# A change to a kernel

A Trainium2 kernel in raw Bass. Each change is traced through the code before it is run; then its result is given, and at the end why.

## The inputs

From the reference program:

~~~python
kernel_name = 'mk_vit_tower_postln_d1_tok_img1024_r4_1daa1b'
~~~

The reference program's inputs, by name, type and shape:

~~~text
x: float32 [32, 256, 64, 2]
L0_tok_log_dt: float32 [256]
L0_tok_inv_A_real: float32 [256, 64]
L0_tok_A_imag: float32 [256, 64]
L0_tok_B_ri: float32 [256, 64, 2]
L0_attn_time_decay: float32 [256]
L0_attn_time_first: float32 [256]
L0_attn_W_tm: float32 [256, 768]
L0_attn_g1: float32 [256]
L0_attn_b1: float32 [256]
L0_attn_tmk: float32 [1, 1, 256]
L0_attn_tmv: float32 [1, 1, 256]
L0_attn_tmr: float32 [1, 1, 256]
L0_attn_W_cm: float32 [256, 1024]
L0_attn_W_cp: float32 [1024, 256]
L0_attn_g2: float32 [256]
L0_attn_b2: float32 [256]
L0_attn_cmk: float32 [1, 1, 256]
L0_attn_cmr: float32 [1, 1, 256]
L0_ffn_w1_w: float32 [1024, 256]
L0_ffn_w1_s: float32 [1024]
L0_ffn_w2_w: float32 [1024, 256]
L0_ffn_w2_s: float32 [1024]
L0_ffn_h1_w: float32 [1024, 1024]
L0_ffn_h1_s: float32 [1024]
L0_ffn_h2_w: float32 [1024, 1024]
L0_ffn_h2_s: float32 [1024]
L0_ffn_w3_w: float32 [256, 1024]
L0_ffn_w3_s: float32 [256]
~~~

## The kernel

This version passes the check below. Parts that the changes do not touch are left out, as marked.

~~~python
from contextlib import ExitStack
import concourse.bass as bass
from concourse import mybir
F32 = mybir.dt.float32
I32 = mybir.dt.int32
F32R = mybir.dt.float32r
ALU = mybir.AluOpType
ACT = mybir.ActivationFunctionType
P = 128
NB = 32
T = 256
C = 256
NS = 64
F = 1024
NT = 8
# ... lines 16 to 18 left out
FT = F // P
LN = CT * NB
# ... lines 21 to 23 left out
QG = 32
HX = QC * 2 * 16
R16 = 16
# ... lines 27 to 29 left out
SIGMOID, LN_EXP, GELU, SILU = 2, 6, 10, 18
SPLIT = 12
PIECE = 1024
NPIECE = 22
RING = 4
# ... lines 35 to 37 left out
for _name, _n in (("w", CT), ("u", CT), ("tmk", CT), ("tmv", CT), ("tmr", CT), ("g1", CT), ("b1", CT),
                  ("g2", CT), ("b2", CT), ("cmk", CT), ("cmr", CT), ("s1", FT), ("s2", FT), ("sh1", FT),
                  ("sh2", FT), ("s3", CT)):
    COLS[_name] = (sum(n for _, n in COLS.values()), _n)
NCOL = sum(n for _, n in COLS.values())
class Line:
    def __init__(self, sem, steps):
        self.sem, self.steps, self.at = sem, steps, 0
    def step(self, name):
        assert self.steps[self.at] == name, (self.steps[self.at], name)
        self.at = (self.at + 1) % len(self.steps)
        return self.sem, 1
    def value(self, name, n):
        return len(self.steps) * n + self.steps.index(name) + 1
def after(eng, line, name, n):
    if not (isinstance(n, int) and n < 0):
        eng.wait_ge(line.sem, line.value(name, n))
def build(nc, c_in, log_dt, a_re, a_im, b_ri, par, w_tm, w_cs, w1, w2, h1, h2, w3, out, tpq, wlo):
    ctx = ExitStack()
    with ctx:
        def sb(name, shape, dt=F32, stack=ctx):
            return stack.enter_context(nc.sbuf_tensor(name, shape, dt))
        def sem(name):
            return ctx.enter_context(nc.semaphore(name))
# ... lines 62 to 64 left out
        W_h1 = sb("W_h1", [P, FT, F], F32R)
        W_h2 = sb("W_h2", [P, FT, F], F32R)
        W_3 = sb("W_3", [P, FT, C], F32R)
# ... lines 68 to 77 left out
        pq = sb("pq", [P, 2, QC, 2, R16])
        cbt = sb("cbt", [P, 2, QC, 2, NB])
        bd = sb("bd", [P, QC, 2, 2 * NB])
        Vr = sb("Vr", [P, QC, C])
        Vi = sb("Vi", [P, QC, C])
        Vt = sb("Vt", [P, 2, C])
# ... lines 84 to 89 stand in the diff
        xpc = sb("xpc", [P, CT, TOK])
        kk = sb("kk", [P, 2, 2, TOK])
        hres = sb("hres", [P, 2, CT, TOK])
        hx = sb("hx", [P, 2, CT, TOK], F32R)
        ha = sb("ha", [P, 3, 2, TOK], F32R)
# ... lines 95 to 98 left out
        flag = sb("flag", [P, NPIECE + 2])
        flag_i = sb("flag_i", [P, 1], I32)
        lo_w = sb("lo_w", [P, C], F32R)
        staging = ExitStack()
        st = sb("st", [P, RING, PIECE], stack=staging)
        staging.close()
        hb = sb("hb", [P, 2, FT, TOK], F32R)
        setup = ExitStack()
        EX = sb("EX", [P, 2, QP], stack=setup)
        EN = sb("EN", [P, 2, QP], stack=setup)
        EQ = sb("EQ", [P, 2, QP], stack=setup)
        EI = sb("EI", [P, 2, QP], I32, stack=setup)
# ... lines 111 to 117 stand in the diff
        rw = sb("rw", [P, LN, W9])
        mw = sb("mw", [P, LN, W9])
        sw = sb("sw", [P, LN, W9])
        aw = sb("aw", [P, LN, W9])
        e1 = sb("e1", [P, 2, LN, W9])
        e2 = sb("e2", [P, 2, LN, W9])
        t3 = sb("t3", [P, LN, W9])
        bank = [ctx.enter_context(nc.psum_tensor(f"bank{i}", [P, 512], F32)) for i in range(8)]
        S_ST, S_CP, S_A, S_G = 4, 5, 6, 7
# ... lines 127 to 133 left out
        def cur(w):
            return w[..., 1:W9]
        def prv(w):
            return w[..., 0:NT]
        def half(w, h):
            return w[:, h * NB:(h + 1) * NB, :]
# ... lines 140 to 145 left out
        def grid(v):
            return v.rearrange("p q (a b) -> p q a b", b=R16)
        def power(q0, ri, s, n=2):
            v = pq[:, ri, q0:q0 + n, s]
            return (v.unsqueeze(3) if s else v.unsqueeze(2)).broadcast_to([P, n, R16, R16])
# ... lines 151 to 157 left out
        lnA = t3[:].rearrange("p l t -> p (l t)")
        hs1, rs1 = lnA[:, 0:TOK], lnA[:, TOK:2 * TOK]
        sq1 = e2[:, 1].rearrange("p l t -> p (l t)")[:, 0:CT * TOK].rearrange("p (c n) -> p c n", c=CT)
# ... lines 161 to 168 left out
        ld_p = [sem(f"ld_p{i}") for i in range(RING)]
        put_l = [sem(f"put_l{i}") for i in range(RING)]
        w_hi = sem("w_hi")
        w_lo = sem("w_lo")
        w_nz = sem("w_nz")
        fl_sum = sem("fl_sum")
        fl_set = sem("fl_set")
        lo_in = sem("lo_in")
        lo_used = sem("lo_used")
        put_t = sem("put_t")
        put_o = [sem("put_o0"), sem("put_o1")]
        su_vec = sem("su_vec")
        su_pool = sem("su_pool")
        su_act = sem("su_act")
# ... lines 183 to 195 stand in the diff
        b_act = Line(sem("b_act"), ["sq", "kp0", "kp1", "rp0", "rp1", "lnv", "rstd", "rr", "sq3", "lnv3", "rstd3"])
        b_vec = Line(sem("b_vec"), ["xc", "nt", "nv", "ny", "xn", "xg0", "xg1", "r0", "r1"]
                     + [s for i in range(4) for s in (f"k{2*i}", f"k{2*i+1}", f"q{i}")]
                     + ["rv", "x2", "xc3", "nt3", "nv3", "ny3", "h", "hi", "lo"])
        c_pool = Line(sem("c_pool"), [f"l{u}" for u in range(24)])
        c_pe = Line(sem("c_pe"), ["w0", "w1"] + [s for m in range(2, 8) for s in (f"w{m}", f"k{m-2}")] + ["k6", "k7"]
                    + ["h20", "h21", "h22", "y0", "y1", "y2", "h23"] + [f"y{m}" for m in range(3, 8)])
        c_act = Line(sem("c_act"), [f"s{m}" for m in range(8)] + [f"g1{m}" for m in range(8)]
                     + [f"g2{m}" for m in range(8)])
        c_vec = Line(sem("c_vec"), [s for m in range(8) for s in (f"g{m}", f"i{m}")] + [f"i{u}" for u in range(8, 24)]
                     + ["y0", "y1"])
        d_pool = Line(sem("d_pool"), ["sum", "sum_sq"])
        d_pe = Line(sem("d_pe"), ["mean", "var"])
        d_act = Line(sem("d_act"), ["sq", "lnv", "rstd"])
        d_vec = Line(sem("d_vec"), ["xc", "nt", "nv", "ny", "o"])
# ... lines 211 to 219 left out
        def has(stage, n):
            lag = "ABCD".index(stage)
            return not isinstance(n, int) or 0 <= n - lag < CH
        def more(n):
            return not isinstance(n, int) or n + 1 < CH
        def chunk(dram, n):
            return dram[bass.ds(n, 1)].rearrange("o p x -> (o p) x")
        pieces = []
        for j, (w, W) in enumerate(((w1, W_1), (w2, W_2))):
            for c in range(CT):
                pieces.append((w[:, c], W[:, c],
                               wlo[c:LO_H1:2, :, j * P:(j + 1) * P].rearrange("m p x -> p m x"), P))
        for c in range(FT):
            pieces.append((h1[:, c], W_h1[:, c],
                           wlo[LO_H1 + 4 * c:LO_H1 + 4 * c + 4].rearrange("m p x -> p m x"), C))
        for c in range(FT):
            pieces.append((h2[:, c], W_h2[:, c], wlo[LO_H2 + c:LO_W3:FT].rearrange("m p x -> p m x"), C))
        for j in range(2):
            s = slice(4 * j, 4 * j + 4)
# ... lines 239 to 244 stand in the diff
            if step[0] == "k":
                return [LO_H1 + 4 * int(step[1]) + i for i in range(4)]
            if step[0] == "h":
                return [LO_H2 + 8 * int(step[2]) + c for c in range(FT)]
            return [LO_W3 + int(step[1])]
        low_at, low_list = {}, []
        for step in c_pe.steps:
# ... lines 252 to 255 left out
        def _(eng):
# ... lines 257 to 260 left out
            eng.dma_start(aim[:], a_im).then_inc(ld_w, 16)
            eng.dma_start(bmode[:], b_ri).then_inc(ld_w, 16)
            eng.dma_start(cin[:].rearrange("p q r b -> p (q r b)"), c_in[CH - 1]).then_inc(ld_a, 16)
            eng.dma_start(W_tm[:], w_tm).then_inc(ld_tm, 16)
            for i, g in enumerate((3, 0, 1, 2)):
# ... lines 266 to 272 stand in the diff
                after(eng, g_vec, "vw1", n - 1)
                eng.dma_start(cin[:].rearrange("p q r b -> p (q r b)"), chunk(c_in, n)).then_inc(ld_a, 16)
                eng.dma_start(pq[:].rearrange("p r q s l -> p (r q s l)"), chunk(tpq, n)).then_inc(ld_a, 16)
            def load_s(n, i):
                if i >= 2:
                    after(eng, b_pe, f"cp{i - 2}", n)
# ... lines 279 to 284 stand in the diff
                        for j, b in enumerate(low_blocks(step)):
                            pos = low_at[step] + j
                            if not (isinstance(n, int) and NLO * n + pos == 0):
                                eng.wait_ge(lo_used, NLO * n + pos)
                            eng.dma_start(lo_w[:].bitcast(F32), wlo[b]).then_inc(lo_in, 16)
# ... lines 290 to 292 left out
            flag_reg = None
            def stages(n, p):
                nonlocal flag_reg
                if has("A", n) and more(n):
                    load_a(n + 1)
                if has("B", n):
# ... lines 299 to 308 stand in the diff
                    load_s(n - 1, 2)
                if has("C", n):
                    send_low(n - 2, flag_reg, ["h21"])
                if has("B", n):
# ... lines 313 to 316 left out
                if has("C", n):
                    send_low(n - 2, flag_reg, c_pe.steps[c_pe.steps.index("h22"):])
# ... lines 319 to 322 left out
        def _(eng):
# ... lines 324 to 339 left out
            for i in range(NPIECE):
                eng.wait_ge(w_hi, i + 1)
                eng.tensor_tensor(st[:, i % RING], st[:, i % RING], pieces[i][1], ALU.subtract).then_inc(w_lo, 1)
            eng.wait_ge(w_lo, NPIECE)
# ... lines 344 to 346 left out
            did(eng.tensor_tensor(bd[s, 0, 1, NB:], cbt[s, 1, 0, 0], cbt[s, 0, 0, 1], ALU.subtract))
            assert k == BD0_DONE
            def g_modes(n):
                bre = bmode[:, bass.ds(QC * n, QC), 0:1]
                bim = bmode[:, bass.ds(QC * n, QC), 1:2]
                if isinstance(n, int) and n == 0:
# ... lines 353 to 359 left out
                after(eng, a_pe, "tok1", n - 1)
                if isinstance(n, int) and n == 0:
                    eng.wait_ge(su_pe, 1)
                for t in range(2):
# ... lines 364 to 366 left out
                    eng.tensor_tensor(bd[s, :, 1, t * NB:(t + 1) * NB], cbt[s, 1, :, 0], cbt[s, 0, :, 1],
                                      ALU.subtract).then_inc(*g_pool.step(f"bd{2 * t + 1}"))
# ... lines 369 to 371 left out
            def g_re(n, g):
                after(eng, g_vec, f"vw{1 - g}", n - 1 + g)
                if g == 0:
                    after(eng, d_pool, "sum_sq", n - 4)
                if isinstance(n, int) and n == 0:
# ... lines 377 to 381 left out
            def a_sum(n, p):
                after(eng, a_act, "x", n)
                after(eng, a_vec, "y", n - 1)
                if isinstance(n, int) and n == 0:
                    eng.wait_ge(su_vec, A0_DONE)
                eng.tensor_tensor(win1(hs1), cur(half(xw[:, p], 0)), cur(half(xw[:, p], 1)),
                                  ALU.add).then_inc(*a_pool.step("sum"))
            def a_sum_sq(n, p):
# ... lines 390 to 395 stand in the diff
                    eng.wait_ge(su_vec, X1_FIXED)
                after(eng, b_vec, "h", n - 1)
                eng.tensor_tensor(win1(hsB), cur(half(x1w[:, p], 0)), cur(half(x1w[:, p], 1)),
                                  ALU.add).then_inc(*b_pool.step("sum"))
            def b_sum_sq(n, p):
                after(eng, b_act, "sq", n)
                after(eng, b_pe, "mean", n)
                eng.tensor_tensor(hsB, sqB[:, 0], sqB[:, 1], ALU.add).then_inc(*b_pool.step("sum_sq"))
            def b_xx(n, p):
                after(eng, b_vec, "lo", n - 1)
                eng.tensor_tensor(win(x2[:]), cur(xw[:, p]), cur(x1w[:, p]), ALU.add).then_inc(*b_pool.step("xx"))
# ... lines 407 to 414 left out
            def c_low(n, u):
                after(eng, c_vec, f"i{u}", n)
                eng.tensor_tensor(split_to(u, 1), gt[:, u % 2], split_to(u, 0), ALU.subtract).then_inc(*c_pool.step(f"l{u}"))
            def d_sum(n, p):
                after(eng, c_vec, "y1", n)
                after(eng, d_vec, "nv", n - 1)
                eng.tensor_tensor(hs4[:], hres[:, p, 0], hres[:, p, 1], ALU.add).then_inc(*d_pool.step("sum"))
            def d_sum_sq(n, p):
                after(eng, d_act, "sq", n)
                after(eng, d_pe, "mean", n)
                eng.tensor_tensor(hs4[:], sq4[:, 0], sq4[:, 1], ALU.add).then_inc(*d_pool.step("sum_sq"))
# ... lines 426 to 431 left out
            def lows(n, a, b):
                if has("C", n):
                    for u in range(a, b):
                        c_low(n - 2, u)
# ... lines 436 to 441 stand in the diff
                    a_sum(*a)
                if D:
                    d_sum(*d)
                if A and more(n):
# ... lines 446 to 448 left out
                if B:
# ... lines 450 to 453 left out
                if A:
                    a_sum_sq(*a)
                lows(n, 5, 8)
                if A and more(n):
# ... lines 458 to 463 stand in the diff
                    g_re(n + 1, 1)
                    g_im(n + 1, 1)
                lows(n, 16, 18)
                if B:
                    b_sum3(*b)
                lows(n, 18, 20)
                if B:
# ... lines 471 to 474 left out
        def _(eng):
# ... lines 476 to 479 left out
                ins.then_inc(su_act, 1)
            def tables(which):
                eng.add_instruction(mybir.InstLoadActFuncSet(
                    name=nc.get_next_instruction_name(), act_func_set_id=which,
# ... lines 484 to 499 stand in the diff
                if i + RING - 2 < NPIECE:
                    load_piece(i + RING - 2)
# ... lines 502 to 509 stand in the diff
                               bank[S_A][:, 0:2 * 2 * NB].rearrange("p (c t b) -> p c t b", c=2, t=2)[:, :, 1, :], ACT.Copy))
            assert k == X0_DONE
            eng.wait_ge(su_vec, XC0_DONE)
            did(eng.activation(sq1[:, :, 0:NB], xn[:, :, 0:NB], ACT.Square))
# ... lines 514 to 516 left out
            tables(LN_EXP)
# ... lines 518 to 524 left out
            def rstd(line, lnv, rst, n, dst, stat=S_ST):
                eng.activation(dst, bank[stat][:, TOK:2 * TOK], ACT.Ln, bias=eps_c[:, 0:1]).then_inc(*line.step(lnv))
                after(eng, line, lnv, n)
                eng.activation(dst, dst, ACT.Exp, scale=-0.5).then_inc(*line.step(rst))
            def a_x(n, p):
                after(eng, a_act, "rp1", n - 1)
                if isinstance(n, int) and n == 0:
                    eng.wait_ge(su_act, X0_DONE)
                eng.activation(xw[:, p, :, 0], xw[:, 1 - p, :, NT], ACT.Copy).then_inc(*a_act.step("x_slot"))
                after(eng, a_pe, "tok1", n)
                after(eng, b_pool, "xx", n - 2)
                src = bank[S_A][:].rearrange("p (c t b) -> p c t b", c=CT, b=NB)
                dst = cur(xw[:, p]).rearrange("p (c b) t -> p c t b", c=CT)
                eng.activation(dst, src, ACT.Copy).then_inc(*a_act.step("x"))
# ... lines 539 to 541 left out
            def a_prev(n, p):
                after(eng, a_act, "x", n)
                after(eng, a_vec, "ry", n - 1)
                if isinstance(n, int) and n == 0:
                    eng.wait_ge(su_vec, A0_DONE)
                for name, w, tm in (("kp", kw, "tmk"), ("vp", vw, "tmv"), ("rp", rw, "tmr")):
                    for h in range(CT):
                        eng.activation(cur(half(w[:], h)), prv(half(xw[:, p], h)), ACT.Copy,
                                       scale=one_minus(tm, h)).then_inc(*a_act.step(f"{name}{h}"))
            def a_rstd(n, p):
                tables(LN_EXP)
                after(eng, a_pe, "var", n)
                rstd(a_act, "lnv", "rstd", n, rs1)
# ... lines 555 to 561 stand in the diff
                after(eng, a_vec, "mx", n)
                eng.activation(cur(e1[:]), cur(e1[:]), ACT.Exp).then_inc(*a_act.step("ef1"))
                eng.activation(cur(e2[:]), cur(e2[:]), ACT.Exp, scale=-1.0).then_inc(*a_act.step("ef2"))
            def a_sig(n, p):
                after(eng, a_vec, "r1", n)
                eng.activation(cur(rw[:]), cur(rw[:]), ACT.Sigmoid).then_inc(*a_act.step("sig"))
# ... lines 568 to 570 left out
            def b_prev(n, p):
                after(eng, b_vec, "x2", n - 1)
                for h in range(CT):
                    eng.activation(win1(xpc[:, h]), prv(half(x1w[:, p], h)), ACT.Copy,
                                   scale=one_minus("cmk", h)).then_inc(*b_act.step(f"kp{h}"))
                for h in range(CT):
                    eng.activation(win1(rr[:, h]), prv(half(x1w[:, p], h)), ACT.Copy,
                                   scale=one_minus("cmr", h)).then_inc(*b_act.step(f"rp{h}"))
            def b_rstd(n, p):
                after(eng, b_pe, "var", n)
# ... lines 581 to 587 left out
            def b_rstd3(n, p):
                tables(LN_EXP)
# ... lines 590 to 599 left out
            def c_gelu(n, layer, m):
                u = 8 * layer + m
                after(eng, c_pe, "k7" if layer == 1 else f"h2{m // 2}", n)
                gt_free(eng, n, u)
                eng.activation(gt[:, u % 2], bank[m // 2][:, (m % 2) * TOK:(m % 2 + 1) * TOK], ACT.Gelu,
                               scale=col("sh1" if layer == 1 else "sh2", m)).then_inc(*c_act.step(f"g{layer}{m}"))
# ... lines 606 to 610 left out
            def d_rstd(n, p):
                after(eng, d_pe, "var", n)
                rstd(d_act, "lnv", "rstd", n, rs4[:], S_A)
            def stages(n, p):
                A, B, Cc, D = has("A", n), has("B", n), has("C", n), has("D", n)
                a, b, d = (n, p), (n - 1, 1 - p), (n - 3, 1 - p)
                def silu(*tiles):
                    if Cc:
# ... lines 619 to 622 left out
                if Cc:
                    tables(SILU)
                silu(0)
                if B:
# ... lines 627 to 630 left out
                if B:
                    b_prev(*b)
                silu(2, 3)
                if B or D:
                    tables(LN_EXP)
                if B:
# ... lines 637 to 639 left out
                if Cc:
                    tables(SILU)
# ... lines 642 to 650 left out
                if Cc:
                    tables(GELU)
                    for m in range(8):
                        c_gelu(n - 2, 1, m)
                if A or B:
                    tables(SIGMOID)
                if A:
                    a_sig(*a)
                if B:
                    b_sig(*b)
                if A:
                    tables(LN_EXP)
                    a_exp(*a)
                if Cc:
                    tables(GELU)
                    for m in range(4):
                        c_gelu(n - 2, 2, m)
# ... lines 668 to 677 stand in the diff
            k = 0
            def did(ins, then=None):
                nonlocal k
                k += 1
                ins.then_inc(su_vec, 1)
# ... lines 683 to 694 left out
            did(eng.tensor_scalar(EN[:], EN[:], magic, None, ALU.subtract))
# ... lines 696 to 708 left out
            b2, den, num = EQ[:, 0], EQ[:, 1], EN[:, 0]
            did(eng.tensor_tensor(b2, b, b, ALU.mult))
            did(eng.tensor_scalar(EN[:, 1], a, -1.0, 1.0, ALU.mult, ALU.add))
            did(eng.tensor_tensor(den, EN[:, 1], EN[:, 1], ALU.mult))
            did(eng.tensor_tensor(den, den, b2, ALU.add))
            did(eng.scalar_tensor_tensor(num, a, 1.0, EN[:, 1], ALU.add, ALU.mult))
            did(eng.tensor_tensor(num, num, b2, ALU.subtract))
            did(eng.reciprocal(EN[:, 1], den))
            did(eng.tensor_tensor(Z[:, 0, :, 0, 0], num, EN[:, 1], ALU.mult))
            did(eng.scalar_tensor_tensor(Z[:, 1, :, 0, 0], b, 2.0, EN[:, 1], ALU.mult, ALU.mult))
            for j in range(7):
                r0, i0 = Z[:, 0, :, j // 4, j % 4], Z[:, 1, :, j // 4, j % 4]
                r1, i1 = Z[:, 0, :, (j + 1) // 4, (j + 1) % 4], Z[:, 1, :, (j + 1) // 4, (j + 1) % 4]
                did(eng.tensor_tensor(r1, r0, r0, ALU.mult))
                did(eng.tensor_tensor(num, i0, i0, ALU.mult))
# ... lines 724 to 731 stand in the diff
                did(eng.memset(t[:, 1, :, 0], 0.0))
                did(eng.tensor_copy(t[:, :, :, 1], zg[:, :, :, 0]))
                for j in range(1, 4):
                    n = 1 << j
                    re, im = t[:, 0, :, 0:n], t[:, 1, :, 0:n]
                    zr = zg[:, 0, :, j:j + 1].broadcast_to([P, 2 * QG, n])
                    zi = zg[:, 1, :, j:j + 1].broadcast_to([P, 2 * QG, n])
                    did(eng.tensor_tensor(t[:, 0, :, n:2 * n], re, zr, ALU.mult))
                    did(eng.tensor_tensor(zt[:, 0, :, 0:n], im, zi, ALU.mult))
                    did(eng.tensor_tensor(t[:, 0, :, n:2 * n], t[:, 0, :, n:2 * n], zt[:, 0, :, 0:n], ALU.subtract))
                    did(eng.tensor_tensor(t[:, 1, :, n:2 * n], re, zi, ALU.mult))
                    did(eng.tensor_tensor(zt[:, 1, :, 0:n], im, zr, ALU.mult))
                    did(eng.tensor_tensor(t[:, 1, :, n:2 * n], t[:, 1, :, n:2 * n], zt[:, 1, :, 0:n], ALU.add))
                assert k == TG_DONE[i], (i, k)
                if i == 0:
                    did(eng.tensor_copy(pq[:, :, QC - 1], tg[:, :, QG - 1]))
            eng.wait_ge(put_t, 128)
            did(eng.memset(wdec[:, :, 0], NEG_INF))
            for h in range(CT):
                did(eng.tensor_copy(half(wdec[:], h)[:, :, 1:W9], col("w", h).unsqueeze(2).broadcast_to([P, NB, NT])))
            for w in (e1, e2, kw, vw, rw, mw, sw, aw, t3):
                did(eng.memset(w[:], 0.0))
            did(eng.tensor_tensor(grid(Vr[:, 0:1]), power(QC - 1, 0, 1, 1), power(QC - 1, 0, 0, 1), ALU.mult))
            did(eng.tensor_tensor(grid(Vt[:, 0:1]), power(QC - 1, 1, 1, 1), power(QC - 1, 1, 0, 1), ALU.mult))
            did(eng.tensor_tensor(Vr[:, 0], Vr[:, 0], Vt[:, 0], ALU.subtract))
# ... lines 757 to 766 left out
            did(eng.tensor_tensor(n0, x0, bank[S_ST][:, 0:NB].unsqueeze(1).broadcast_to([P, CT, NB]), ALU.subtract))
# ... lines 768 to 777 left out
            for j, (w, tm) in enumerate(((mw, "tmk"), (aw, "tmv"), (rw, "tmr"))):
                for h in range(CT):
                    dst = half(w[:], h)[:, :, NT]
                    did(eng.tensor_scalar(dst, x0[:, h], one_minus(tm, h), None, ALU.mult))
                    at = (2 * j + h) * NB
                    did(eng.scalar_tensor_tensor(dst, bank[S_A][:, at:at + NB], col(tm, h), dst, ALU.mult, ALU.add))
# ... lines 784 to 790 left out
            def g_re(n, g):
                V = Vr[:, 2 * g:2 * g + 2]
                if g == 0:
                    eng.wait_ge(ld_a, 16 + 32 * (n + 1))
                    after(eng, a_pe, "tok1", n - 1)
                    if isinstance(n, int) and n == 0:
# ... lines 797 to 800 left out
                eng.tensor_tensor(V, V, Vt[:], ALU.subtract).then_inc(*g_vec.step(f"vs{g}"))
# ... lines 802 to 815 left out
            def a_center(n, p):
                after(eng, a_pe, "mean", n)
                after(eng, a_pe, "kvr2", n - 1)
                x = cur(xw[:, p]).rearrange("p (c b) t -> p c b t", c=CT)
                m = win1(bank[S_ST][:, 0:TOK]).unsqueeze(1).broadcast_to([P, CT, NB, NT])
                eng.tensor_tensor(xn[:].rearrange("p c (b t) -> p c b t", t=NT), x, m, ALU.subtract).then_inc(*a_vec.step("xc"))
# ... lines 822 to 829 left out
            def a_mix(n, j):
                name, w, tm = (("k", kw, "tmk"), ("v", vw, "tmv"), ("r", rw, "tmr"))[j]
                after(eng, a_act, "rp1", n)
                after(eng, a_pe, f"kvr{j}", n)
                for h in range(CT):
                    dst = cur(half(w[:], h))
                    eng.scalar_tensor_tensor(dst, win1(bank[GATE[j % 2]][:, h * TOK:(h + 1) * TOK]), col(tm, h), dst,
# ... lines 837 to 839 left out
            def wkv_max(n, p):
                after(eng, a_vec, "x1", n - 1)
                eng.tensor_copy(kw[:, :, 0], mw[:, :, NT]).then_inc(*a_vec.step("mc"))
                after(eng, a_vec, "mc", n)
                eng.tensor_tensor_scan(flat(mw[:]), flat(wdec[:]), flat(kw[:]), 0.0, ALU.add, ALU.max).then_inc(*a_vec.step("m"))
                after(eng, a_vec, "m", n)
# ... lines 846 to 853 stand in the diff
                after(eng, a_vec, "sc", n)
                eng.tensor_tensor_scan(flat(sw[:]), flat(e1[:, 0]), flat(e2[:, 0]), 0.0, ALU.mult, ALU.add).then_inc(*a_vec.step("s"))
            def wkv_bb(n, p):
                after(eng, a_act, "lns", n)
                eng.tensor_tensor(t3[:], t3[:], mw[:], ALU.add).then_inc(*a_vec.step("bb"))
                after(eng, a_vec, "bb", n)
                for i, (name, s) in enumerate((("dl", lambda h: col("w", h)), ("gm", lambda h: negu[:, h:h + 1]))):
                    for h in range(CT):
                        eng.scalar_tensor_tensor(cur(half(e1[:, i], h)), prv(half(t3[:], h)), s(h), cur(half(kw[:], h)),
                                                 ALU.add, ALU.subtract).then_inc(*a_vec.step(f"{name}{h}"))
                after(eng, a_vec, "gm1", n)
                eng.tensor_scalar(cur(e2[:]), cur(e1[:]), 0.0, None, ALU.max).then_inc(*a_vec.step("mn"))
                after(eng, a_vec, "mn", n)
                eng.tensor_scalar(cur(e1[:]), cur(e1[:]), 0.0, None, ALU.min).then_inc(*a_vec.step("mx"))
            def wkv_aa(n, p):
                after(eng, a_act, "ef2", n)
                eng.tensor_tensor(cur(e2[:, 0]), cur(e2[:, 0]), cur(vw[:]), ALU.mult).then_inc(*a_vec.step("ev"))
                eng.tensor_copy(e2[:, 0, :, 0], aw[:, :, NT]).then_inc(*a_vec.step("ac"))
                after(eng, a_vec, "ac", n)
                eng.tensor_tensor_scan(flat(aw[:]), flat(e1[:, 0]), flat(e2[:, 0]), 0.0, ALU.mult, ALU.add).then_inc(*a_vec.step("aa"))
                eng.scalar_tensor_tensor(cur(t3[:]), cur(e1[:, 1]), WKV_EPS, cur(e2[:, 1]), ALU.add, ALU.add).then_inc(*a_vec.step("den"))
            def wkv_num(n, p):
                after(eng, a_vec, "den", n)
                eng.tensor_tensor(cur(e1[:, 1]), cur(e1[:, 1]), prv(aw[:]), ALU.mult).then_inc(*a_vec.step("n1"))
# ... lines 878 to 888 stand in the diff
                eng.tensor_tensor(cur(e1[:, 1]), cur(e1[:, 1]), cur(rw[:]), ALU.mult).then_inc(*a_vec.step("ry"))
                after(eng, a_vec, "ry", n)
                after(eng, b_pool, "xx", n - 2)
                after(eng, b_act, "rp1", n - 2)
                after(eng, a_vec, "x1s", n - 1)
                eng.tensor_tensor(cur(x1w[:, p]), cur(e1[:, 1]), cur(xw[:, p]), ALU.add).then_inc(*a_vec.step("x1"))
                eng.tensor_copy(x1w[:, p, :, 0], x1w[:, 1 - p, :, NT]).then_inc(*a_vec.step("x1s"))
            def b_center(n, p):
                after(eng, b_pe, "mean", n)
                after(eng, b_pe, "cm3", n - 1)
                x = cur(x1w[:, p]).rearrange("p (c b) t -> p c b t", c=CT)
                m = win1(bank[S_ST][:, 0:TOK]).unsqueeze(1).broadcast_to([P, CT, NB, NT])
                eng.tensor_tensor(xn2[:].rearrange("p c (b t) -> p c b t", t=NT), x, m, ALU.subtract).then_inc(*b_vec.step("xc"))
# ... lines 902 to 931 left out
            def b_center3(n, p):
                after(eng, b_pe, "mean3", n)
                after(eng, b_pool, "sum3", n)
                eng.tensor_tensor(x2[:], x2[:], both(bank[S_ST][:, 0:TOK]), ALU.subtract).then_inc(*b_vec.step("xc3"))
            def b_out(n, p):
                after(eng, b_act, "rstd3", n)
                newton(b_vec, n, rsB, hsB, "3")
                if not (isinstance(n, int) and n < 2):
                    eng.wait_ge(put_o[p], 8 * (n - p))
                eng.scalar_tensor_tensor(hres[:, p], x2[:], -0.5, both(rsB), ALU.mult, ALU.mult).then_inc(*b_vec.step("h"))
                after(eng, b_vec, "h", n)
                after(eng, c_pe, "w7", n - 1)
                eng.tensor_copy(hx[:, 0], hres[:, p]).then_inc(*b_vec.step("hi"))
                after(eng, b_vec, "hi", n)
                eng.tensor_tensor(hx[:, 1], hres[:, p], hx[:, 0], ALU.subtract).then_inc(*b_vec.step("lo"))
# ... lines 947 to 953 left out
            def c_high(n, u):
# ... lines 955 to 958 left out
                elif u >= 16:
                    after(eng, c_act, f"g2{m}", n)
                    after(eng, c_pe, f"y{m - 3}" if m >= 3 else "k7", n)
                elif m >= 3:
# ... lines 963 to 971 left out
            def d_center(n, p):
                after(eng, d_pe, "mean", n)
                eng.tensor_tensor(hres[:, p], hres[:, p], both(bank[S_A][:, 0:TOK]), ALU.subtract).then_inc(*d_vec.step("xc"))
# ... lines 975 to 979 left out
            def set_flag():
                eng.wait_ge(w_nz, NPIECE)
                eng.tensor_reduce(flag[:, NPIECE:NPIECE + 1], flag[:, 0:NPIECE], mybir.AxisListType.X,
                                  ALU.max).then_inc(w_nz, 1)
                eng.wait_ge(w_nz, NPIECE + 1)
                eng.tensor_scalar(flag[:, NPIECE:NPIECE + 1], flag[:, NPIECE:NPIECE + 1], 0.0, None,
                                  ALU.not_equal).then_inc(w_nz, 1)
                eng.wait_ge(fl_sum, 1)
                eng.tensor_scalar(flag[:, NPIECE + 1:], bank[S_G][:, 0:1], 0.0, None, ALU.not_equal).then_inc(w_nz, 1)
                eng.wait_ge(w_nz, NPIECE + 3)
                eng.tensor_copy(flag_i[:], flag[:, NPIECE + 1:]).then_inc(fl_set, 1)
# ... lines 991 to 993 left out
            def stages(n, p):
                nonlocal k
                A, B, Cc, D = has("A", n), has("B", n), has("C", n), has("D", n)
                a, b, c, d = (n, p), (n - 1, 1 - p), (n - 2, p), (n - 3, 1 - p)
                def gates(*tiles):
                    if Cc:
                        for m in tiles:
                            c_gate(n - 2, m)
                def highs(*tiles):
# ... lines 1003 to 1011 stand in the diff
                    assert k == X1_FIXED
                gates(0)
                if B:
                    b_center(*b)
# ... lines 1016 to 1019 left out
                if B:
# ... lines 1021 to 1030 left out
                if B:
# ... lines 1032 to 1047 left out
                if B:
# ... lines 1049 to 1053 left out
                if B:
# ... lines 1055 to 1057 left out
                if B:
# ... lines 1059 to 1062 left out
                if B:
                    b_res(*b)
                if A and more(n):
                    g_im(n + 1, 1)
                if A:
                    wkv_num(*a)
                highs(18, 19)
                if B:
# ... lines 1071 to 1081 stand in the diff
                if isinstance(n, int) and n == 1:
                    set_flag()
            iterations(eng, stages)
        @block.tensor
        def _(eng):
# ... lines 1087 to 1106 left out
            def a_tok(n, g):
                if g == 0:
                    if isinstance(n, int) and n == 0:
# ... lines 1110 to 1120 left out
                last.then_inc(*a_pe.step(f"tok{g}"))
            def mean(x, stat=S_ST):
                return mm(bank[stat][:, 0:TOK], mean_w[:], x, True, True)
            def var(x, stat=S_ST):
                return mm(bank[stat][:, TOK:2 * TOK], mean_w[:], x, True, True)
            def b_mean(n, p):
                after(eng, b_pool, "sum", n)
                after(eng, b_vec, "nv3", n - 1)
                if isinstance(n, int) and n == 0:
                    after(eng, a_vec, "nv", 0)
                mean(hsB).then_inc(*b_pe.step("mean"))
            def b_var(n, p):
                after(eng, b_pool, "sum_sq", n)
                var(hsB).then_inc(*b_pe.step("var"))
            def a_mean(n, p):
                after(eng, a_pool, "sum", n)
                after(eng, b_vec, "nv", n - 1)
                mean(hs1).then_inc(*a_pe.step("mean"))
            def a_var(n, p):
                after(eng, a_pool, "sum_sq", n)
                var(hs1).then_inc(*a_pe.step("var"))
            def d_mean(n, p):
                after(eng, d_pool, "sum", n)
                if has("A", n + 3):
                    after(eng, a_act, "x", n + 3)
                if has("B", n + 2):
                    after(eng, b_vec, "k7", n + 1)
                mean(hs4[:], S_A).then_inc(*d_pe.step("mean"))
            def d_var(n, p):
                after(eng, d_pool, "sum_sq", n)
                var(hs4[:], S_A).then_inc(*d_pe.step("var"))
# ... lines 1152 to 1158 left out
            def b_var3(n, p):
                after(eng, b_pool, "sum_sq3", n)
                var(hsB).then_inc(*b_pe.step("var3"))
            def a_kvr(n, p, j):
# ... lines 1163 to 1174 left out
                last.then_inc(*a_pe.step(f"kvr{j}"))
# ... lines 1176 to 1210 left out
            def c_w(n, m):
                if m == 0:
                    after(eng, b_vec, "lo", n)
                    after(eng, c_vec, "y1", n - 1)
                elif m >= 2:
# ... lines 1216 to 1221 left out
                with eng.If(flag_reg):
# ... lines 1223 to 1226 left out
            def c_k(n, m):
# ... lines 1228 to 1230 left out
                todo = [(bank[o // 2][:, (o % 2) * TOK:(o % 2 + 1) * TOK], W_h1[:, m, o * P:(o + 1) * P], ha[:, m % 3, part],
                         m == 0 and o % 2 == 0 and part == 0)
                        for o in range(FT) for part in range(2)]
                for o, w, x, start in todo[:-1]:
                    mm(o, w, x, start, m == 7, skip_group_check=True)
                with eng.If(flag_reg):
                    for i in range(4):
                        low(n, f"k{m}", i, [(bank[i][:, j * TOK:(j + 1) * TOK], lo_w[:, j * P:(j + 1) * P], ha[:, m % 3, 0])
# ... lines 1239 to 1251 stand in the diff
                        low(n, f"h2{i}", c, [(bank[i][:, j * TOK:(j + 1) * TOK], lo_w[:, j * P:(j + 1) * P], hb[:, 0, c])
                                             for j in range(2)])
                o, w, x, _ = todo[-1]
                mm(o, w, x, False, True, skip_group_check=True).then_inc(*c_pe.step(f"h2{i}"))
            def c_y(n, m):
# ... lines 1257 to 1266 left out
                with eng.If(flag_reg):
# ... lines 1268 to 1270 left out
            flag_reg = None
            def stages(n, p):
                nonlocal flag_reg
                A, B, Cc, D = has("A", n), has("B", n), has("C", n), has("D", n)
                a, b, d = (n, p), (n - 1, 1 - p), (n - 3, 1 - p)
                if isinstance(n, int) and n == 2:
                    after(eng, a_vec, "r1", 1)
                    eng.wait_ge(w_nz, NPIECE + 2)
                    mm(bank[S_G][:, 0:1], mean_w[:], flag[:, NPIECE:NPIECE + 1], True, True).then_inc(fl_sum, 1)
                    eng.wait_ge(fl_set, 1)
                    flag_reg = eng.value_load(flag_i[0:1, 0:1], min_val=0, max_val=1)
                def ffn(*steps):
                    if Cc:
                        for step in steps:
                            {"w": c_w, "k": c_k, "h": c_h, "y": c_y}[step[0]](n - 2, int(step[1]))
                ffn("w0")
                if B:
                    b_mean(*b)
                ffn("w1")
                if D:
                    d_mean(*d)
                ffn("w2", "k0", "w3", "k1")
                if B:
# ... lines 1294 to 1296 left out
                ffn("w4", "k2")
                if A:
                    a_mean(*a)
                ffn("w5", "k3", "w6", "k4")
                if A:
                    a_var(*a)
                ffn("w7", "k5", "k6")
                if B:
                    b_cm(n - 1, 0)
                ffn("k7")
# ... lines 1307 to 1311 left out
                if B:
                    b_cm(n - 1, 1)
                    b_cp(n - 1, 0)
                ffn("h0")
                if B:
                    b_cm(n - 1, 2)
                    b_cp(n - 1, 1)
                ffn("h1")
                if B:
                    b_cm(n - 1, 3)
                    b_cp(n - 1, 2)
                    b_cp(n - 1, 3)
# ... lines 1324 to 1331 stand in the diff
                    a_tok(n + 1, 0)
                    a_tok(n + 1, 1)
                ffn("y6", "y7")
            a_tok(0, 0)
# ... lines 1336 to 1351 left out
def kernel(**inputs):
# ... lines 1353 to 1368 left out
    cm = a["L0_attn_W_cm"].reshape(CT, P, FT, P).transpose(2, 1, 0, 3).reshape(FT, P, C)
    cp = a["L0_attn_W_cp"].reshape(FT, P, C)
# ... lines 1371 to 1397 left out
~~~

## The check

Each version is built for the chip and then run in the instruction-level simulator with its race detector on. The run must end, and the outputs must be finite and agree with the reference within bounds. A version can fail by a data race, a semaphore race, a deadlock, NaN or inf, wrong values, a read of memory that it has not written, or a refusal by the build. The simulator fills memory that was never written with NaN and refuses most reads of bytes that still belong to an earlier tile. The race detector takes semaphore waits and drains, with what follows from them, as order. Queue order serves between TensorE's matmuls and transposes, except in the row-tile case below; on another engine it does not order a compute instruction's write after an earlier compute instruction's read, whatever the distance. It also counts as data races, when nothing orders them, two engines on one PSUM bank and 32-partition quadrant, reads included; two matmuls from different row tiles of one tiling mode into one bank and quadrant; and two Pool instructions in which different Q7 cores both read or both write the same 16 partitions, the cores being counted from each operand's start partition. A wait on an engine's compute instruction covers its earlier compute instructions. Most reads of SBUF or PSUM bytes last written under another tensor's name are refused, padding included.

## Change 1, to the kernel above

~~~diff
--- before.py
+++ after.py
@@ -84,6 +84,9 @@
         xn = sb("xn", [P, CT, TOK])
         xw = sb("xw", [P, 2, LN, W9])
         x1w = sb("x1w", [P, 2, LN, W9])
+        staging_b = ExitStack()
+        tg_b = sb("tg_b", [P, 2, QG, 2, R16], stack=staging_b)
+        staging_b.close()
         xn2 = sb("xn2", [P, CT, TOK])
         x2 = sb("x2", [P, CT, TOK])
         rr = sb("rr", [P, CT, TOK])
@@ -111,7 +114,7 @@
         aim = sb("aim", [P, QP], stack=setup)
         Z = sb("Z", [P, 2, QP, 2, 4], stack=setup)
         zt = sb("zt", [P, 2, 2 * QG, 8], stack=setup)
-        tg = sb("tg", [P, 2, QG, 2, R16], stack=setup)
+        tgs = [tg_b, sb("tg", [P, 2, QG, 2, R16], stack=setup)]
         setup.close()
         kw = sb("kw", [P, LN, W9])
         vw = sb("vw", [P, LN, W9])
@@ -183,13 +186,13 @@
         su_pe = sem("su_pe")
         g_pool = Line(sem("g_pool"), ["cb_re", "cb_im", "bd0", "bd1", "bd2", "bd3", "vt0", "vu0", "vt1", "vu1"])
         g_vec = Line(sem("g_vec"), [f"{s}{g}" for g in range(2) for s in ("vr", "vs", "vi", "vw")])
-        a_pool = Line(sem("a_pool"), ["sum", "sum_sq"])
+        a_pool = Line(sem("a_pool"), ["sum", "sum_sq", "d2"])
         a_pe = Line(sem("a_pe"), ["tok0", "tok1", "mean", "var", "kvr0", "kvr1", "kvr2"])
         a_act = Line(sem("a_act"), ["x_slot", "x", "sq", "kp0", "kp1", "vp0", "vp1", "rp0", "rp1", "lnv", "rstd",
                                     "sig", "d1", "d2", "lns", "ef1", "ef2"])
         a_vec = Line(sem("a_vec"), ["xc", "nt", "nv", "ny", "xn", "xg0", "xg1", "k0", "k1", "v0", "v1", "r0", "r1",
-                                    "mc", "m", "d10", "d11", "d2", "sc", "s", "bb", "dl0", "dl1", "gm0", "gm1",
-                                    "mn", "mx", "ev", "ac", "aa", "den", "n1", "n2", "n3", "rec", "y", "ry", "x1", "x1s"])
+                                    "mc", "m", "d10", "d11", "sc", "s", "bb", "dl0", "dl1", "gm0", "gm1",
+                                    "mn", "mx", "ev", "ac", "aa", "den", "n1", "n2", "n3", "rec0", "rec1", "y", "ry", "x1", "x1s"])
         b_pool = Line(sem("b_pool"), ["sum", "sum_sq", "xx", "sum3", "sum_sq3"])
         b_pe = Line(sem("b_pe"), ["mean", "var", "cm0", "cm1", "cp0", "cm2", "cp1", "cm3", "cp2", "cp3",
                                   "mean3", "var3"])
@@ -239,6 +242,8 @@
             pieces.append((w3[:, s].rearrange("p k x -> p (k x)"), W_3[:, s].rearrange("p k x -> p (k x)"),
                            wlo[LO_W3 + 4 * j:LO_W3 + 4 * j + 4].rearrange("m p x -> p m x"), C))
         assert len(pieces) == NPIECE
+        def slot_value(q):
+            return 16 * len(range(q, NPIECE, RING))
         def low_blocks(step):
             if step[0] == "w":
                 return [2 * int(step[1]) + c for c in range(CT)]
@@ -266,7 +271,7 @@
                 eng.wait_ge(su_vec, TG_DONE[i])
                 for ri in range(2):
                     eng.dma_start(tpq[8 * g:8 * g + 8, :, ri * HX:(ri + 1) * HX].rearrange("n p x -> p n x"),
-                                  tg[:, ri].rearrange("p (n q) s r -> p n (q s r)", n=8)).then_inc(put_t, 16)
+                                  tgs[i % 2][:, ri].rearrange("p (n q) s r -> p n (q s r)", n=8)).then_inc(put_t, 16)
             eng.wait_ge(put_t, 128)
             def load_a(n):
                 after(eng, g_pool, "vu1", n - 1)
@@ -279,6 +284,21 @@
                 else:
                     after(eng, b_pe, f"cp{i + 2}", n - 1)
                 eng.dma_start(wcs[:, i % 2].rearrange("p m x -> p (m x)"), w_cs[i]).then_inc(ld_s[i % 2], 16)
+            def all_low():
+                def store(i):
+                    eng.wait_ge(w_lo, NPIECE + i + 1)
+                    dst, wid = pieces[i][2:]
+                    eng.dma_start(dst, st[:, i % RING].rearrange("p (m x) -> p m x", x=wid)).then_inc(put_l[i % RING], 16)
+                with eng.If(flag_reg):
+                    for i in range(NPIECE):
+                        if i >= RING:
+                            eng.wait_ge(put_l[i % RING], 16 * (i // RING))
+                        eng.dma_start(st[:, i % RING], pieces[i][0]).then_inc(ld_p[i % RING], 16)
+                        if i:
+                            store(i - 1)
+                    store(NPIECE - 1)
+                    for q in range(RING):
+                        eng.wait_ge(put_l[q], slot_value(q))
             def send_low(n, flag_reg, steps):
                 with eng.If(flag_reg):
                     for step in steps:
@@ -299,10 +319,9 @@
                     load_s(n - 1, 0)
                     load_s(n - 1, 1)
                 if isinstance(n, int) and n == 2:
-                    for q in range(RING):
-                        eng.wait_ge(put_l[q], 16 * len(range(q, NPIECE, RING)))
                     eng.wait_ge(fl_set, 1)
                     flag_reg = eng.value_load(flag_i[0:1, 0:1], min_val=0, max_val=1)
+                    all_low()
                 if has("C", n):
                     send_low(n - 2, flag_reg, c_pe.steps[:c_pe.steps.index("h21")])
                 if has("B", n):
@@ -390,6 +409,9 @@
                 after(eng, a_act, "sq", n)
                 after(eng, a_pe, "mean", n)
                 eng.tensor_tensor(hs1, sq1[:, 0], sq1[:, 1], ALU.add).then_inc(*a_pool.step("sum_sq"))
+            def a_d2(n, p):
+                after(eng, a_vec, "m", n)
+                eng.tensor_tensor(cur(e2[:, 0]), cur(kw[:]), cur(mw[:]), ALU.subtract).then_inc(*a_pool.step("d2"))
             def b_sum(n, p):
                 after(eng, a_vec, "x1s", n)
                 if isinstance(n, int) and n == CH - 1:
@@ -436,6 +458,12 @@
             def stages(n, p):
                 A, B, D = has("A", n), has("B", n), has("D", n)
                 a, b, d = (n, p), (n - 1, 1 - p), (n - 3, 1 - p)
+                if isinstance(n, int) and n == 2:
+                    eng.wait_ge(fl_set, 1)
+                    with eng.If(eng.value_load(flag_i[0:1, 0:1], min_val=0, max_val=1)):
+                        for i in range(NPIECE):
+                            eng.wait_ge(ld_p[i % RING], slot_value(i % RING) + 16 * (i // RING + 1))
+                            eng.tensor_tensor(st[:, i % RING], st[:, i % RING], pieces[i][1], ALU.subtract).then_inc(w_lo, 1)
                 if B:
                     b_sum(*b)
                 if A:
@@ -458,6 +486,8 @@
                     g_re(n + 1, 0)
                     g_im(n + 1, 0)
                 lows(n, 8, 16)
+                if A:
+                    a_d2(*a)
                 if B:
                     b_xx(*b)
                 if A and more(n):
@@ -484,16 +514,13 @@
                     engine=mybir.EngineType.Activation, ins=[], outs=[]))
             def load_piece(i):
                 if i >= RING:
-                    eng.wait_ge(put_l[i % RING], 16 * (i // RING))
                     eng.wait_ge(w_nz, i - RING + 1)
                 eng.dma_start(st[:, i % RING], pieces[i][0]).then_inc(ld_p[i % RING], 16)
-            def low_out(i):
+            def any_low(i):
                 eng.wait_ge(w_lo, i + 1)
                 if i:
                     eng.wait_ge(w_nz, i)
                 eng.activation(junk, st[:, i % RING], ACT.Abs, accum_out=flag[:, i:i + 1]).then_inc(w_nz, 1)
-                dst, wid = pieces[i][2:]
-                eng.dma_start(dst, st[:, i % RING].rearrange("p (m x) -> p m x", x=wid)).then_inc(put_l[i % RING], 16)
             for i in range(RING - 2):
                 load_piece(i)
             for i in range(NPIECE):
@@ -502,8 +529,8 @@
                 eng.wait_ge(ld_p[i % RING], 16 * (i // RING + 1))
                 eng.activation(pieces[i][1], st[:, i % RING], ACT.Copy).then_inc(w_hi, 1)
                 if i >= 1:
-                    low_out(i - 1)
-            low_out(NPIECE - 1)
+                    any_low(i - 1)
+            any_low(NPIECE - 1)
             xw0 = xw[:, 1, :, NT]
             eng.wait_ge(su_pe, 1)
             did(eng.activation(xw0.rearrange("p (c b) -> p c b", c=CT),
@@ -555,7 +582,7 @@
             def a_exp(n, p):
                 after(eng, a_vec, "d11", n)
                 eng.activation(cur(e1[:, 0]), cur(e1[:, 0]), ACT.Exp).then_inc(*a_act.step("d1"))
-                after(eng, a_vec, "d2", n)
+                after(eng, a_pool, "d2", n)
                 eng.activation(cur(e2[:, 0]), cur(e2[:, 0]), ACT.Exp).then_inc(*a_act.step("d2"))
                 after(eng, a_vec, "s", n)
                 eng.activation(t3[:], sw[:], ACT.Ln, bias=eps_c[:, 1:2]).then_inc(*a_act.step("lns"))
@@ -668,10 +695,14 @@
                 if B:
                     b_sq3(*b)
                 if Cc:
-                    for m in range(4, 8):
+                    for m in range(4, 6):
                         c_gelu(n - 2, 2, m)
                 if B:
                     b_rstd3(*b)
+                if Cc:
+                    tables(GELU)
+                    for m in range(6, 8):
+                        c_gelu(n - 2, 2, m)
             iterations(eng, stages)
         @block.vector
         def _(eng):
@@ -724,8 +755,9 @@
                 did(eng.tensor_tensor(r1, r1, num, ALU.subtract))
                 did(eng.scalar_tensor_tensor(i1, r0, 2.0, i0, ALU.mult, ALU.mult))
             for i, g in enumerate((3, 0, 1, 2)):
-                if i:
-                    eng.wait_ge(put_t, 32 * i)
+                tg = tgs[i % 2]
+                if i >= 2:
+                    eng.wait_ge(put_t, 32 * (i - 1))
                 t = tg[:].rearrange("p r q s l -> p r (q s) l")
                 zg = Z[:, :, g * QG:(g + 1) * QG].rearrange("p r q s j -> p r (q s) j")
                 did(eng.memset(t[:, 0, :, 0], 1.0))
@@ -846,8 +878,6 @@
                 for h in range(CT):
                     eng.scalar_tensor_tensor(cur(half(e1[:, 0], h)), prv(half(mw[:], h)), col("w", h), cur(half(mw[:], h)),
                                              ALU.add, ALU.subtract).then_inc(*a_vec.step(f"d1{h}"))
-                after(eng, a_pe, "var", n)
-                eng.tensor_tensor(cur(e2[:, 0]), cur(kw[:]), cur(mw[:]), ALU.subtract).then_inc(*a_vec.step("d2"))
                 eng.tensor_copy(e2[:, 0, :, 0], sw[:, :, NT]).then_inc(*a_vec.step("sc"))
             def wkv_sum(n, p):
                 after(eng, a_act, "d2", n)
@@ -878,11 +908,12 @@
                 eng.tensor_tensor(cur(e2[:, 1]), cur(e2[:, 1]), cur(vw[:]), ALU.mult).then_inc(*a_vec.step("n2"))
                 after(eng, a_vec, "n2", n)
                 eng.tensor_tensor(cur(e1[:, 1]), cur(e1[:, 1]), cur(e2[:, 1]), ALU.add).then_inc(*a_vec.step("n3"))
-            def wkv_rec(n, p):
+            def wkv_rec(n, h):
                 after(eng, a_vec, "den", n)
-                eng.reciprocal(cur(t3[:]), cur(t3[:])).then_inc(*a_vec.step("rec"))
+                w = cur(half(t3[:], h))
+                eng.reciprocal(w, w).then_inc(*a_vec.step(f"rec{h}"))
             def wkv_out(n, p):
-                after(eng, a_vec, "rec", n)
+                after(eng, a_vec, "rec1", n)
                 eng.tensor_tensor(cur(e1[:, 1]), cur(e1[:, 1]), cur(t3[:]), ALU.mult).then_inc(*a_vec.step("y"))
                 after(eng, a_act, "sig", n)
                 after(eng, a_vec, "y", n)
@@ -1003,9 +1034,6 @@
                     if Cc:
                         for u in tiles:
                             c_high(n - 2, u)
-                if isinstance(n, int) and n == 2:
-                    for q in range(RING):
-                        eng.wait_ge(put_l[q], 16 * len(range(q, NPIECE, RING)))
                 if isinstance(n, int) and n == CH:
                     after(eng, a_vec, "x1s", CH - 1)
                     did(eng.tensor_copy(x1w[:, 1, :, NT], x1_first[:]))
@@ -1071,11 +1099,12 @@
                     b_center3(*b)
                 highs(20, 21)
                 if A:
-                    wkv_rec(*a)
+                    wkv_rec(n, 0)
+                if B:
+                    b_out(*b)
                 highs(22, 23)
-                if B:
-                    b_out(*b)
-                if A:
+                if A:
+                    wkv_rec(n, 1)
                     wkv_out(*a)
                 if Cc:
                     c_res(*c)
@@ -1239,13 +1268,15 @@
                                             for j in range(2)])
                 o, w, x, _ = todo[-1]
                 mm(o, w, x, False, m == 7, skip_group_check=True).then_inc(*c_pe.step(f"k{m}"))
-            def c_h(n, i):
+            def c_h(n, i, between=None):
                 after(eng, c_act, f"g1{2 * i + 1}", n)
                 todo = [(bank[i][:, j * TOK:(j + 1) * TOK], W_h2[:, c, (2 * i + j) * P:(2 * i + j + 1) * P], hb[:, part, c], c)
                         for j in range(2) for c in range(FT) for part in range(2)]
                 for q, (o, w, x, c) in enumerate(todo[:-1]):
                     if i == 0 and q < 2 * FT and q % 2 == 0:
                         after(eng, c_pool, f"l{8 + c}", n)
+                    if q == 2 * FT and between:
+                        between()
                     mm(o, w, x, q == 0, False, skip_group_check=True)
                 with eng.If(flag_reg):
                     for c in range(FT):
@@ -1324,8 +1355,10 @@
                 ffn("h2")
                 if B:
                     b_mean3(*b)
-                ffn("y0", "y1", "y2", "h3")
-                if B:
+                ffn("y0", "y1", "y2")
+                if Cc:
+                    c_h(n - 2, 3, (lambda: b_var3(*b)) if B else None)
+                elif B:
                     b_var3(*b)
                 ffn("y3", "y4", "y5")
                 if A and more(n):
~~~

### Trace

1. The hunks in order.
   - `tg_b`: 2·32·2·16 floats = 8 KiB, allocated and released ahead of `xn2`, `x2`, `rr`, `xpc`.
   - `tgs`: two buffers replace `tg`.
   - Lines: `a_pool` gains "d2"; `a_vec` loses "d2" and splits "rec" into "rec0", "rec1".
   - `slot_value(q)`: final counts per ring slot.
   - Sync: the tpq stores read `tgs[i % 2]`, semaphore `put_t`.
   - Sync: `all_low` reloads `st` and stores `wlo` under the flag; the `put_l` wait goes.
   - Pool: `a_d2`, a flagged loop at n == 2, a call of `a_d2`.
   - Act: set-up stores dropped, `any_low`; `a_exp` waits on the pool; the last two gelus move after `b_rstd3`.
   - Vector: tg loop wait; d2 and its "var" wait removed; halves of the reciprocal; `put_l` wait removed; `b_out` moved.
   - PE: `c_h` takes `between`, so `b_var3` runs inside h3.

2. Does `tg_b` collide with its overlay? Vector writes it in set-up, and Sync's stores read it. Vector then runs `eng.wait_ge(put_t, 128)`, the total of eight stores, before anything later in its program. `xn2` is written by `b_center` at n = 1, after that. `rr` and `xpc` are written by Act at n = 1 in `b_prev`, reading `x1w` that Vector produced; the exact wait at n = 1 stands partly in left-out lines. Each of these tensors is written under its own name before use in the printed lines. Nothing is found here.

3. Line counts. `a_vec` issues d10, d11, sc in `wkv_max`, then n3, rec0, rec1, y in the tail; `wkv_num` is called before `wkv_rec(n, 0)`. `a_pool` issues sum, sum_sq, d2 in that order. The `step` assertions hold for the printed calls.

4. The tpq stores, run by hand. Vector's loop:
   - i = 0 fills `tgs[0]` = `tg_b`, no wait, reaching TG_DONE[0].
   - i = 1 fills `tgs[1]`, no wait, reaching TG_DONE[1].
   - i = 2 fills `tgs[0]` again, after `eng.wait_ge(put_t, 32 * (i - 1))` = 32.
   - i = 3 fills `tgs[1]` after `put_t` ≥ 64.

   Sync's loop: `eng.wait_ge(su_vec, TG_DONE[i])`, then two stores, each `.then_inc(put_t, 16)`. It has no wait on `put_t` until 128, after the loop.

   Question: when Vector waits for 32 at i = 2, which increments may be outstanding? Vector has already finished i = 1, so TG_DONE[1] can be reached and Sync may have issued all four stores of i = 0 and i = 1. Their increments total 64. The wait for 32 is then met by any 32 of them: one store of `tgs[0]` and one of `tgs[1]`, or partial counts of all four. The Trainium skill, in its DMA page, states that a DMA's 16 increments come from engines that finish independently, that completion is not FIFO per issuing engine, and that two DMAs in flight sharing one semaphore let such a wait pass early; it asks for one semaphore per in-flight slot.

5. Is there another line that closes step 4? The form before waited `32 * i` before filling at i. At i = 1 that was 32 with only two stores issued, at i = 2 it was 64 with four, at i = 3 it was 96 with six: always every increment issued so far, so unambiguous. The change keeps the one semaphore but lets a second pair of stores be in flight. Sync's loop is printed whole and holds no serialising wait. At i = 3 the same recurs: wait 64 while six stores (96) may be issued. If the wait passes early, `eng.memset(t[:, 1, :, 0], 0.0)` and its neighbours overwrite `tg_b` while a store still reads it, so a data hazard lies behind the ambiguous wait. The fault stands on every schedule the ordering allows.

6. The second `st` pass. Set-up loads leave ld_p at 96, 96, 80, 80, which is `slot_value`. Pool waits `slot_value(i % RING) + 16 * (i // RING + 1)`: piece 0 needs 112, piece 4 needs 128, piece 21 (slot 1) needs 96 + 96 = 192. Sync reloads slot i % 4 only after `put_l` ≥ 16·(i // 4), the store of piece i − 4, which itself waited on `w_lo`. So each slot has a single load in flight, with its own semaphore. At the end `put_l[q]` reaches `slot_value(q)`. These counts agree.

7. Does `hb`, which shares bytes with `st`, get written too early once Vector's `put_l` wait is gone? With the flag set, PE's low matmuls wait on `lo_in`, whose DMAs Sync issues after `all_low` has waited for every store; gelu, and so `hb`, follows k7. With the flag clear, `st` is last touched in set-up, and `set_flag` waits `w_nz` ≥ NPIECE. Either way closed. Pool's flagged loop waits for `fl_set`, which Vector raises at the end of n == 1 after PE's first matmul of n == 2; Pool's stage 1 is complete by then, so no cycle.

8. Act's set-up ring: iteration i loads piece i + 2 after w_nz ≥ i − 1, raised by `any_low(i - 2)` in iteration i − 1. It moves on.

9. `a_d2` on Pool. Operands `e2`, `kw`, `mw` are SBUF fp32, legal there. The wait on `a_vec` "m" covers Vector's earlier reads of e2, including the previous aa scan; Vector had waited for Act's ef2. Act's exponent waits for `a_pool` "d2", and the later writers of `kw` and `mw` follow that through `wkv_sum`. The "sc" copy touches column 0 only, disjoint from `cur`. Could Pool's place after `lows(8, 16)` make a cycle with Vector's `wkv_sum`? Vector's middle order is in left-out lines; Act's gelu layer 1 precedes `a_exp`, which suggests highs of that layer come earlier, but units 14 and 15 and the second `g_re` remain undecided.

10. The tail reorder. PE runs y0 to y2, then half of h3, then var3; var3 needs sum_sq3, which needs sq3, which Act issues before gelus 4 and 5. `b_rstd3` then needs var3, and gelus 6 and 7 need h23, after it. Vector's `b_out` needs rstd3 and precedes `highs(22, 23)`. Acyclic on the printed lines. var3 writes bank 4 while h3 accumulates in bank 3, so the bits of h3 are untouched. `tables(GELU)` restores the set after LN_EXP.

11. Weighing. The one definite fault is met in set-up: the wait on `put_t` for 32 at i = 2, which increments from the stores of i = 0 and i = 1 can both meet. It is an ambiguous semaphore wait first, and a write over a buffer being stored second. The deadlock question of step 9 is only possible. The forecast is a semaphore race.

Verdict before the run: it fails with a semaphore race (chance of passing: 8 in 100).

### Result

The version failed with a semaphore race.

~~~text
SemaphoreRace: DVE (I-5232) waits for semaphore $120 put_t >= 32, which can be met by SP (I-61) (incremented it to 16), SP (I-62) (incremented it to 32) and also by SP (I-62) (incremented it to 32), SP (I-64) (incremented it to 48): on hardware the wait may pass after either.
~~~

## Trying a fix

Step 4 found this fault: DVE I-5232 is the wait for 32 at i = 2, met by I-61 and I-62 of `tgs[0]` or by I-62 and I-64, the latter a store of `tgs[1]`. Step 5's wait for 64 at i = 3 has the same slip.

~~~diff
--- before.py
+++ after.py
@@ -270,4 +270,6 @@
             for i, g in enumerate((3, 0, 1, 2)):
                 eng.wait_ge(su_vec, TG_DONE[i])
+                if i:
+                    eng.wait_ge(put_t, 32 * i)
                 for ri in range(2):
                     eng.dma_start(tpq[8 * g:8 * g + 8, :, ri * HX:(ri + 1) * HX].rearrange("n p x -> p n x"),
~~~

Sync now issues each pair only after `put_t` holds 32 * i, so every later increment follows those that Vector's 32 and 64 count; both buffers stay in use. Sync's new waits count only stores already issued, so they add no cycle, and the total stays 128. The risk is a fault hidden behind this one, chiefly the Pool and Vector order left undecided in step 9. Chance of passing: 77 in 100.

The patched version passed the check.

The run confirms that the patched version passes with both waits on `put_t` closed and the total still 128; it was not run on a chip. The patch removes the fault but adds more order than needed: Sync holds each pair of stores until the pair before has landed, so stores of the two buffers no longer overlap. Vector can still fill one buffer while the other is stored.

## Why change 1 failed

The deciding rule is that a wait for a count of DMA increments is sound only if each increment it does not count is ordered after the wait, or after the increments it counts. For the increments of I-64 neither held: Sync had no wait on `put_t` between the two pairs, and by the Trainium skill's DMA page DMAs in flight on one semaphore can fill each other's count. Before the change Vector waited for every increment issued so far. A chip would be exposed too: the next fill could overwrite a buffer while a store still reads it, spoiling `tpq`.

The trace in hindsight. The forecast was right, and steps 4 and 5 decided it. Step 7's cover for `hb` with the flag clear, "`set_flag` waits `w_nz` ≥ NPIECE", is printed and stands. Step 2's claim for `rr` and `xpc` rested on left-out lines, as did the open end of step 9. The failing run stopped at the wait in set-up and settled neither; the patched version, which keeps those lines, passes and so answers the cycle doubt of step 9 for the simulator.

To carry over. When a change, such as a second staging buffer, lets further DMAs that raise one semaphore be in flight, check that a wait for the older ones cannot be met by increments of the newer ones. One semaphore per buffer keeps the count exact where that buffer's next stores follow the wait, as they do here; so does holding the newer pair until the older has landed, at the price of their overlap.
